# Longer lead for the edge-attribute sums: prologue order on the Vector, Tensor and Sync queues, and the strip schedule derived from it

A Trainium2 kernel in raw Bass, reviewed for correctness before it was run.

## The reference

~~~python
import numpy as np
import jax
import jax.numpy as jnp
def _softmax(x, axis=-1):
    return jax.nn.softmax(x, axis=axis)
def _gelu(x):
    return jax.nn.gelu(x, approximate=True)
def _silu(x):
    return jax.nn.silu(x)
def _sigmoid(x):
    return jax.nn.sigmoid(x)
def _layernorm(x, axis=-1, eps=1e-05):
    m = jnp.mean(x, axis=axis, keepdims=True)
    v = jnp.var(x, axis=axis, keepdims=True)
    return (x - m) / jnp.sqrt(v + eps)
def _scatter_add(tgt, idx, src, axis=0):
    return tgt.at[idx].add(src)
def _segment_sum(src, seg, n):
    return jax.ops.segment_sum(src, seg, n)
kernel_name = 'mk_gnn_preln_d1_gnn_r32_9c816e'
def setup_inputs(seed: int=0):
    np.random.seed(seed)
    _w = jnp.asarray
    def _rec_inputs():
        import jax
        import jax.numpy as jnp
        _gk = jax.random.key(seed)
        x = -0.0003713 + 1 * jax.random.normal(jax.random.fold_in(_gk, 1), (3125, 128), jnp.float32)
        _s = jax.random.randint(jax.random.fold_in(_gk, 2), (50000,), 0, 3125, jnp.int32)
        _d = jax.random.randint(jax.random.fold_in(_gk, 3), (50000,), 0, 3125, jnp.int32)
        _loop = jnp.arange(3125, dtype=jnp.int32)
        src = jnp.concatenate([_s, _d, _loop])
        dst = jnp.concatenate([_d, _s, _loop])
        _o = jnp.argsort(dst, stable=True)
        src = src[_o]
        dst = dst[_o]
        edge_attr_16 = jax.random.uniform(jax.random.fold_in(_gk, 11), (103125, 16), jnp.float32, 0.0, 1)
        return (x, src, dst, edge_attr_16)
    x, src, dst, edge_attr_16 = _rec_inputs()
    def _L0_gnn_setup():
        import jax, jax.numpy as jnp
        import numpy as np
        N_NODES = 3125
        N_EDGES = 50000
        EMB = 128
        EDGE_F = 16
        BN_EPS = 1e-05
        def _gin_conv(x, src, dst, edge_attr, w1, b1, bn_w, bn_b, w2, b2, ew, eb):
            edge_emb = edge_attr @ ew.T + eb
            n = x.shape[0]
            agg_x = jax.ops.segment_sum(x[src], dst, num_segments=n) + x
            agg_e = jax.ops.segment_sum(edge_emb, dst, num_segments=n) + eb
            h = jnp.concatenate([agg_x, agg_e], axis=1)
            h = h @ w1.T + b1
            mean = jnp.mean(h, axis=0)
            var = jnp.mean((h - mean) ** 2, axis=0)
            h = (h - mean) * jax.lax.rsqrt(var + BN_EPS) * bn_w + bn_b
            h = jax.nn.relu(h)
            return h @ w2.T + b2
        key = jax.random.key(seed)
        ks = jax.random.split(key, 12)
        s = 0.05
        x = jax.random.normal(ks[0], (N_NODES, EMB), jnp.float32)
        edge_attr = jax.random.uniform(ks[1], (N_EDGES, EDGE_F), jnp.float32)
        edge_index = jax.random.randint(ks[2], (2, N_EDGES), 0, N_NODES, jnp.int32)
        W1 = jax.random.normal(ks[3], (5, 2 * EMB, 2 * EMB), jnp.float32) * s
        B1 = jax.random.normal(ks[4], (5, 2 * EMB), jnp.float32) * s
        BNW = jax.random.uniform(ks[5], (5, 2 * EMB), jnp.float32, 0.5, 1.5)
        BNB = jax.random.normal(ks[6], (5, 2 * EMB), jnp.float32) * s
        W2 = jax.random.normal(ks[7], (5, EMB, 2 * EMB), jnp.float32) * s
        B2 = jax.random.normal(ks[8], (5, EMB), jnp.float32) * s
        EW = jax.random.normal(ks[9], (5, EMB, EDGE_F), jnp.float32) * s
        EB = jax.random.normal(ks[10], (5, EMB), jnp.float32) * s
        return {'x': x, 'edge_attr': edge_attr, 'W1': W1, 'B1': B1, 'BNW': BNW, 'BNB': BNB, 'W2': W2, 'B2': B2, 'EW': EW, 'EB': EB, 'edge_index': edge_index}
    _L0_gnn_all = _L0_gnn_setup()
    _L0_gnn_in = {k: v for k, v in _L0_gnn_all.items() if k in ('W1', 'B1', 'BNW', 'BNB', 'W2', 'B2', 'EW', 'EB')}
    del _L0_gnn_all
    return {'x': x, 'src': src, 'dst': dst, 'edge_attr_16': edge_attr_16, 'L0_gnn_W1': _L0_gnn_in['W1'], 'L0_gnn_B1': _L0_gnn_in['B1'], 'L0_gnn_BNW': _L0_gnn_in['BNW'], 'L0_gnn_BNB': _L0_gnn_in['BNB'], 'L0_gnn_W2': _L0_gnn_in['W2'], 'L0_gnn_B2': _L0_gnn_in['B2'], 'L0_gnn_EW': _L0_gnn_in['EW'], 'L0_gnn_EB': _L0_gnn_in['EB']}
def reference(x, src, dst, edge_attr_16, L0_gnn_W1, L0_gnn_B1, L0_gnn_BNW, L0_gnn_BNB, L0_gnn_W2, L0_gnn_B2, L0_gnn_EW, L0_gnn_EB):
    import jax
    import jax.numpy as jnp
    def _L0_gnn_ref(x, edge_attr, W1, B1, BNW, BNB, W2, B2, EW, EB, edge_index):
        import jax, jax.numpy as jnp
        import numpy as np
        N_NODES = 3125
        N_EDGES = 50000
        EMB = 128
        EDGE_F = 16
        BN_EPS = 1e-05
        def _gin_conv(x, src, dst, edge_attr, w1, b1, bn_w, bn_b, w2, b2, ew, eb):
            edge_emb = edge_attr @ ew.T + eb
            n = x.shape[0]
            agg_x = jax.ops.segment_sum(x[src], dst, num_segments=n) + x
            agg_e = jax.ops.segment_sum(edge_emb, dst, num_segments=n) + eb
            h = jnp.concatenate([agg_x, agg_e], axis=1)
            h = h @ w1.T + b1
            mean = jnp.mean(h, axis=0)
            var = jnp.mean((h - mean) ** 2, axis=0)
            h = (h - mean) * jax.lax.rsqrt(var + BN_EPS) * bn_w + bn_b
            h = jax.nn.relu(h)
            return h @ w2.T + b2
        src, dst = (edge_index[0], edge_index[1])
        h = x
        for l in range(5):
            h = _gin_conv(h, src, dst, edge_attr, W1[l], B1[l], BNW[l], BNB[l], W2[l], B2[l], EW[l], EB[l])
            if l < 4:
                h = jax.nn.relu(h)
        return h
    edge_index = jnp.stack([src, dst])
    h = jnp.maximum(_layernorm(x, axis=-1), 0.0)
    x = x + _L0_gnn_ref(h, edge_attr_16, L0_gnn_W1, L0_gnn_B1, L0_gnn_BNW, L0_gnn_BNB, L0_gnn_W2, L0_gnn_B2, L0_gnn_EW, L0_gnn_EB, edge_index)
    return x
_drawn_inputs = setup_inputs
def setup_inputs(seed=0):
    import zlib
    import numpy as np
    out = dict(_drawn_inputs(seed))
    spreads = {}
    factors = {}
    for name, (base, spread) in spreads.items():
        noise = np.random.default_rng([zlib.crc32(name.encode()), seed]).standard_normal(out[name].shape)
        drawn = base * np.exp(spread * noise) if base else spread * noise
        out[name] = jnp.asarray(drawn.astype(out[name].dtype))
    for name, factor in factors.items():
        out[name] = (out[name] * factor).astype(out[name].dtype)
    return out
~~~

## The kernel before

This version passed the check below.

Parts that the change does not touch are left out, as marked.

~~~python
import concourse.bass as bass
from concourse import mybir
from contextlib import ExitStack
P = 128
N_NODES, D = 3125, 128
N_EDGES, EDGE_F = 103125, 16
HID = 2 * D
LAYERS = 5
EPS = 1e-5
NODE_TILES = -(-N_NODES // P)
LAST_ROWS = N_NODES - (NODE_TILES - 1) * P
REC = 1 + EDGE_F
GW = 6
SG = 3
SC = SG * GW
COLS = 25 * 7 * SC
STRIPS = COLS // SC
GROUPS = COLS // GW
CHUNKS = 7
CW = COLS // CHUNKS
CSTRIPS = CW // SC
T = 2
WIN = T * P
STEP = 8
AW = NODE_TILES * GW
SLOTS = 2
CNT_BANKS = 3
FIRSTS = -(-N_EDGES // WIN) - 1
LIN = (FIRSTS + 1) * WIN
PAIRS = LIN + WIN
FAR = 1 << 20
GB = 106
BLOCKS = -(-GROUPS // GB)
ROW_TILES = 33
RUN = 11
TILES = ROW_TILES * NODE_TILES
STEPS = -(-(-(-N_EDGES // P)) // RUN)
DW = 40
LEAD = 2
ATTR_PARTS = ((0, 2), (2, 6), (6, 12), (12, 18), (18, 25))
DST_ROWS = (13, 12)
ORDER = -(-N_EDGES // P)
SELF_TILE = TILES
BATCH = 5
PAD_TILES = TILES + NODE_TILES
BATCHES = PAD_TILES // BATCH
UNITS = -(-NODE_TILES // 4)
UW = 4 * P
TERMS = 6
SK = TERMS * REC
PIECES = 2
LN_SCALE = 1024.0
TOP = 2.0 ** 14
ALU = mybir.AluOpType
ACT = mybir.ActivationFunctionType
F32, BF16, FP16, I32 = mybir.dt.float32, mybir.dt.bfloat16, mybir.dt.float16, mybir.dt.int32
AX = mybir.AxisListType
W1A, W2T, B1, BNW, BNB, B2 = 0, 256, 512, 514, 516, 518
WP_COLS = 646
W1B, EWB = 0, 256
MP_COLS = 256 + SK
PLUS1, S_A, S_B, M_A, M_B, EPSC, ZERO, STACK = 0, 1, 2, 3, 4, 5, 6, 8
C_COLS = STACK + SK
ds = bass.ds
STAGE, DST_AT, TAB_AT, X_AT, ATTR_AT = 616, 1640, 1706, 1772, 2028
COUNT_AT, KEYS_AT, KEYS_OUT_AT = 0, 8, 9
CHECK_AT, SUMS_AT, SQUARES_AT, SHIFT_AT, NORM_AT = 18, 7, 20, 34, 36
AGG0_AT, AGG0_SPAN = 74, 100
class Steps:
    def __init__(self, engine, sem, base=0):
        self.engine, self.sem, self.base, self.n = engine, sem, base, 0
    def then(self, ins):
        self.n += 1
        ins.then_inc(self.sem, 1)
        self.engine.wait_ge(self.sem, self.base + self.n)
def window_of(i, q):
    return P * (i // 3) + 43 * (i % 3) + 4 * q - 17
def last_step(c):
    return max(i for i in range(STEPS) if window_of(i, 0) < (c + 1) * CW)
def step_strip(i):
    return max(i - LEAD, 0)
def ln_tiles(u, at):
    return range(2 * (u - at), min(2 * (u - at) + 2, NODE_TILES)) if at <= u else ()
def diag_pieces():
    pieces = []
    for k in range(NODE_TILES):
        a, end = k * P, min((k + 1) * P, COLS)
        while a < end:
            b = min(end, (a // CW + 1) * CW)
            pieces.append((k, a, b))
            a = b
    return pieces
def agg0_steps(u):
    n = CHUNKS * NODE_TILES - NODE_TILES
    return [(j // NODE_TILES, j % NODE_TILES) for j in range(n) if AGG0_AT + j * AGG0_SPAN // n == u]
def gin_program(nc, x, first, dst_lin, pair_lin, order, dst_win, src, dst, attr, consts, wpack, mpack, out, rest_dram):
    assert COLS % CHUNKS == 0 and CW % SC == 0 and CHUNKS % 2 == 1 and UNITS % 2 == 1
    assert SG * AW <= 512 and PAD_TILES % BATCH == 0 and TILES * P >= N_EDGES and STEPS * RUN <= TILES
    with ExitStack() as whole:
        def sem(name):
            return whole.enter_context(nc.semaphore(name))
        def sb(ctx, name, shape, dt):
            return ctx.enter_context(nc.sbuf_tensor(name, shape, dt))
        banks = [whole.enter_context(nc.psum_tensor(f"bank{i}", [P, 512], F32)) for i in range(8)]
        adj_t = sb(whole, "adj", [P, NODE_TILES * COLS], BF16)
        adj = adj_t[:, :].rearrange("p (k c) -> p k c", k=NODE_TILES)
        hp_t = sb(whole, "h_pieces", [P, NODE_TILES * PIECES * D], FP16)
        hp = hp_t[:, :].rearrange("p (k s f) -> p k s f", k=NODE_TILES, s=PIECES)
        h1 = sb(whole, "h1", [P, 2, COLS], F32)
        agg0 = h1[:, 1, :]
        s6 = sb(whole, "edge_sums", [SK, COLS], BF16)
        cst = sb(whole, "const_rows", [P, C_COLS], F32)
        wp = sb(whole, "weights", [P, WP_COLS], F32)
        mp = h1[:, 0, COLS - MP_COLS:COLS]
        ident = sb(whole, "ident", [P, P], BF16)
        flag = sb(whole, "flag", [1, 1], I32)
        def units(view, u):
            return view[:, 4 * u:min(4 * u + 4, NODE_TILES)]
        def rest_view(c):
            return h1[:, 0, :].bitcast(BF16)[:, ds(c * (2 * CW), CW)]
        l_c = sem("consts_loaded")
        l_wp = sem("weights_loaded")
        l_mp = sem("edge_weights_loaded")
        hp_done = sem("h_pieces_done")
        with ExitStack() as ctx:
            key_a = sb(ctx, "key_a", [P, BLOCKS * GB, T, 2], BF16)
            off = sb(ctx, "last_column", [P, 1], F32)
# ... lines 128 to 190 left out
            attr_i = wordsf[:, :, ATTR_AT // 2:ATTR_AT // 2 + ROW_TILES * REC]
            ln_sum, ln_minus, ln_sq, ln_sd, ln_inv, ln_rstd, ln_shift = (tab[:, :, n] for n in range(7))
            assert 3 * BLOCKS + 2 + BLOCKS <= 22 and ORDER // 2 + 1 <= 2 * WIN
            s_first = sem("firsts_loaded")
            s_thr = sem("thresholds_made")
            s_lidx = sem("row_indices_made")
            s_row = [sem(f"row{b}_loaded") for b in range(BLOCKS)]
            s_start = sem("starts_made")
            s_pair = [sem(f"pairs{b}_loaded") for b in range(BLOCKS)]
            s_chain = sem("dve_chain")
            s_key = sem("keys_made")
            s_tr = sem("keys_transposed")
            s_kout = sem("keys_out")
            s_iota = sem("iotas_made")
            s_ident0 = sem("ident_zeroed")
            s_ident = sem("ident_made")
            s_tab = sem("tile_firsts_made")
            s_dst = sem("dst_loaded")
            s_order = sem("order_loaded")
            s_chk0 = sem("checks_zeroed")
            s_bad = sem("bad_counted")
            s_all = sem("bad_summed")
            s_flag = sem("flag_made")
            s_sum = sem("ln_sums")
            s_minus = sem("ln_minus_mean")
            s_attr = [sem(f"attr_rows{m}_loaded") for m in range(len(ATTR_PARTS))]
            s_x = sem("x_loaded")
            s_zero = sem("x_pad_zeroed")
            s_diag_m = sem("piece_matrices_made")
            s_oh = sem("onehots_made")
            s_cnt = sem("strip_counted")
            s_ev = sem("strip_evacuated")
            s_doh = sem("dst_onehots_made")
            s_step = sem("attr_step_summed")
            s_att = sem("attr_chunk_summed")
            s_sums = sem("attr_chunk_out")
            s_stk = sem("stack_written")
            s_pc = sem("stack_piece_out")
            s_s6 = sem("edge_sum_pieces")
            s_mv = sem("ln_moments")
            s_sd = sem("ln_deviation")
            s_sh = sem("ln_shift_made")
            s_y = sem("ln_normalised")
            s_hi = sem("ln_high_piece")
            s_own = sem("own_edges_added")
            s_agg0 = sem("first_layer_chunk")
            s_agg0_ev = sem("first_layer_chunk_out")
            cnt_ps, att_ps, stack_ps, agg0_ps = banks[0:CNT_BANKS], banks[3:5], banks[5], banks[6:8]
            PIECES_OWN = diag_pieces()
            def out_view(u):
                return adj[:, :, ds(u * SC, SC)].rearrange("p k (g m) -> p g k m", g=SG)
            def bank_view(b):
                return cnt_ps[b][:, 0:SG * AW].rearrange("p (g k m) -> p g k m", g=SG, m=GW)
            def equal(out, values, key, n, j):
                pairs = values[:, 0:n].rearrange("p (c t) -> p c t", t=2)
                return nc.vector.tensor_tensor(out.rearrange("p (j c t) -> p j c t", j=j, t=2),
                                               pairs.unsqueeze(1).to_broadcast([P, j, n // 2, 2]),
                                               key.unsqueeze(2).to_broadcast([P, j, n // 2, 2]), ALU.is_equal)
            def agg0_products(k, c, bank, stop):
                for s in range(PIECES):
                    last = nc.tensor.matmul(bank[:, 0:CW], hp[:, k, s, :], adj[:, k, ds(c * CW, CW)],
                                            start=(k == 0 and s == 0), stop=stop and s == PIECES - 1)
                return last
            def stack(w):
                return nc.tensor.matmul(stack_ps[0:SK, 0:w], cst[0:REC, STACK:STACK + SK], sums[:, 0:w],
                                        start=True, stop=True, skip_group_check=True)
            def take_off(diag, w):
                return nc.tensor.matmul(stack_ps[0:SK, 0:w], diag[:, :], piece[:, 0:w], start=False, stop=True,
                                        skip_group_check=True)
            def stacked_out(out, w):
                return nc.scalar.activation(out, stack_ps[0:SK, 0:w], ACT.Identity, bias=cst[0:SK, PLUS1:PLUS1 + 1])
            with nc.Block() as block:
                @block.sync
                def _(sp):
                    sp.dma_start(first_i, first.partition_broadcast(P)).then_inc(s_first, 16)
                    for h in range(2):
                        sp.dma_start(order_st(h), order[:, h * (ORDER // 2):(h + 1) * (ORDER // 2) + 1]).then_inc(s_order, 16)
                    at = 0
                    for h in range(2):
                        n = DST_ROWS[h] * ROW_TILES
                        sp.dma_start(dst_st(h), dst_win[:, at:at + n]).then_inc(s_dst, 16)
                        at += n
                    sp.dma_start(cst[:, :], consts).then_inc(l_c, 16)
                    def attr_rows(m):
                        a, b = ATTR_PARTS[m]
                        sp.dma_start(attr_i[:, a:b, :],
                                     attr[:, a * ROW_TILES * REC:b * ROW_TILES * REC].rearrange(
                                         "p (k x) -> p k x", k=b - a)).then_inc(s_attr[m], 16)
                    sp.wait_ge(s_row[0], 16)
                    attr_rows(0)
                    sp.wait_ge(s_pair[0], 16)
                    attr_rows(1)
                    sp.wait_ge(s_zero, 1)
                    sp.dma_start(x_st[:, 0:NODE_TILES - 1, :],
                                 x[0:(NODE_TILES - 1) * P, :].rearrange("(k p) f -> p k f", p=P)).then_inc(s_x, 16)
                    sp.dma_start(x_st[0:LAST_ROWS, NODE_TILES - 1, :],
                                 x[(NODE_TILES - 1) * P:N_NODES, :]).then_inc(s_x, 16)
                    for m in range(2, len(ATTR_PARTS)):
                        attr_rows(m)
                    sp.dma_start(wp[:, :], wpack[0]).then_inc(l_wp, 16)
                    sp.dma_start(mp, mpack[0]).then_inc(l_mp, 16)
                @block.gpsimd
                def _(pool):
                    nc.gpsimd.iota(thr[:, :], [[GW * GB, BLOCKS]], base=0, channel_multiplier=GW,
                                   allow_small_or_imprecise_dtypes=True).then_inc(s_thr, 1)
                    nc.gpsimd.memset(x_st[:, NODE_TILES - 1, :], 0.0).then_inc(s_zero, 1)
                    nc.gpsimd.memset(ident[:, :], 0.0).then_inc(s_ident0, 1)
                    nc.gpsimd.memset(ones[:, :], 1.0)
                    nc.gpsimd.iota(iota_a[:, :].rearrange("p (k m) -> p k m", m=GW), [[STEP, NODE_TILES], [1, GW]], base=0,
                                   channel_multiplier=0, allow_small_or_imprecise_dtypes=True)
                    nc.gpsimd.iota(iota_lo[:, :], [[1, P]], base=0, channel_multiplier=0,
                                   allow_small_or_imprecise_dtypes=True)
                    nc.gpsimd.iota(iota_d, [[1, DW]], base=0, channel_multiplier=0,
                                   allow_small_or_imprecise_dtypes=True).then_inc(s_iota, 1)
                    pool.wait_ge(s_ident0, 1)
                    nc.gpsimd.affine_select(out=ident[:, :], in_=ident[:, :], compare_op=ALU.not_equal, fill=1.0,
                                            base=0, pattern=[[-1, P]], channel_multiplier=1).then_inc(s_ident, 1)
                    def rows(b):
                        pool.wait_ge(s_lidx, 1 if b == 0 else 2)
                        nc.gpsimd.indirect_dma_start(row_st(b), None, dst_lin.rearrange("(r w) -> r w", w=WIN),
                                                     bass.IndirectOffsetOnAxis(row_i[0:GB, b:b + 1], 0)
                                                     ).then_inc(s_row[b], 16)
                    def pairs(b):
                        pool.wait_ge(s_start, b + 1)
                        nc.gpsimd.indirect_dma_start(pair_st(b), None, pair_lin,
                                                     bass.IndirectOffsetOnAxis(start_i[0:GB, b:b + 1], 0)
                                                     ).then_inc(s_pair[b], 16)
                    def low_piece(i):
                        pool.wait_ge(s_hi, i + 1)
                        nc.gpsimd.tensor_tensor(units(hp, i)[:, :, 1, :], units(x_st, i), units(hp, i)[:, :, 0, :],
                                                ALU.subtract).then_inc(hp_done, 1)
                    def add_own(n):
                        k, a, b = PIECES_OWN[n]
                        pool.wait_ge(s_ev, -(-b // SC))
                        nc.gpsimd.tensor_tensor(adj[:, k, a:b], adj[:, k, a:b], ident[:, a - k * P:b - k * P],
                                                ALU.add).then_inc(s_own, 1)
                    nc.gpsimd.iota(tab.rearrange("p k (r q) -> p k r q", r=3), [[P, NODE_TILES], [43, 3], [4, RUN]],
                                   base=-17, channel_multiplier=0,
                                   allow_small_or_imprecise_dtypes=True).then_inc(s_tab, 1)
                    nc.gpsimd.memset(at_least[:, :], 0.0).then_inc(s_chk0, 1)
                    rows(0)
                    pairs(0)
                    for b in range(1, BLOCKS):
                        rows(b)
                    for b in range(1, BLOCKS):
                        pairs(b)
                    n = 0
                    for u in range(STRIPS):
                        if u >= NORM_AT + 4 and (u - NORM_AT) % 4 == 0 and (u - NORM_AT) // 4 <= UNITS:
                            low_piece((u - NORM_AT) // 4 - 1)
                        while n < len(PIECES_OWN) and PIECES_OWN[n][2] <= (u + 1) * SC:
                            add_own(n)
                            n += 1
                    assert n == len(PIECES_OWN)
                    pool.wait_ge(s_own, len(PIECES_OWN))
                @block.vector
                def _(dve):
                    V = nc.vector
                    steps = Steps(dve, s_chain)
                    def dst_one_hots(i):
                        if i >= SLOTS:
                            dve.wait_ge(s_step, i - 1)
                        k, t = i // 3, (i % 3) * RUN
                        V.tensor_tensor(dst_oh[:, i % SLOTS, :].rearrange("p (q w) -> p q w", q=RUN),
                                        iota_d.unsqueeze(1).to_broadcast([P, RUN, DW]),
                                        rel_d[:, k, t:t + RUN].unsqueeze(2).to_broadcast([P, RUN, DW]),
                                        ALU.is_equal).then_inc(s_doh, 1)
                    def starts(b):
                        dve.wait_ge(s_row[b], 16)
                        steps.then(V.tensor_scalar(rel_st(b), row_st(b), thr[0:GB, b:b + 1], None, ALU.is_lt, ALU.add,
                                                   accum_out=count2[0:GB, b:b + 1]))
                        V.scalar_tensor_tensor(start_i[0:GB, b:b + 1], count1[0:GB, b:b + 1], float(WIN),
                                               count2[0:GB, b:b + 1], ALU.mult, ALU.add).then_inc(s_start, 1)
                    def keys(b):
                        dve.wait_ge(s_pair[b], 16)
                        pair = pair_st(b).rearrange("p (e c) -> p e c", c=2)
                        V.tensor_scalar(hi_st(b), pair[:, :, 0], 7, 3, ALU.logical_shift_right, ALU.logical_shift_left)
                        steps.then(V.tensor_scalar(rel_st(b), pair[:, :, 1], thr[0:GB, b:b + 1], -1.0, ALU.subtract, ALU.max))
                        V.tensor_scalar(at_least[0:GB, 2 + b:3 + b], rel_st(b)[:, WIN - 1:WIN], -float(GW), None, ALU.add)
                        V.scalar_tensor_tensor(lo_st(b), hi_st(b), -float(P // STEP), pair[:, :, 0], ALU.mult,
                                               ALU.add).then_inc(s_key, 1)
                        V.scalar_tensor_tensor(a_st(b), rel_st(b), float(GW), hi_st(b), ALU.min, ALU.add).then_inc(s_key, 1)
                    dve.wait_ge(s_first, 16)
                    dve.wait_ge(s_thr, 1)
                    steps.then(V.tensor_scalar(less_st(0), first_i[0:GB, :], thr[0:GB, 0:1], None, ALU.is_lt, ALU.add,
                                               accum_out=count1[0:GB, 0:1]))
                    V.tensor_copy(row_i[0:GB, 0:1], count1[0:GB, 0:1]).then_inc(s_lidx, 1)
                    for b in range(1, BLOCKS):
                        last = V.tensor_scalar(less_st(b), first_i[0:GB, :], thr[0:GB, b:b + 1], None, ALU.is_lt, ALU.add,
                                               accum_out=count1[0:GB, b:b + 1])
                    steps.then(last)
                    V.tensor_copy(row_i[0:GB, 1:BLOCKS], count1[0:GB, 1:BLOCKS]).then_inc(s_lidx, 1)
                    dve.wait_ge(s_order, 32)
                    dve.wait_ge(s_chk0, 1)
                    for h in range(2):
                        steps.then(V.tensor_tensor(moved, order_st(h)[:, 1:], order_st(h)[:, 0:ORDER // 2], ALU.subtract))
                        steps.then(V.tensor_scalar(moved, moved, 0.0, None, ALU.add, ALU.min,
                                                   accum_out=at_least[:, h:h + 1]))
                    starts(0)
                    dve.wait_ge(s_dst, 32)
                    dve.wait_ge(s_tab, 1)
                    at = 0
                    for h in range(2):
                        part = slice(at, at + DST_ROWS[h])
                        last = V.tensor_tensor(rel_d[:, part, :], dst_st(h).rearrange("p (k t) -> p k t", t=ROW_TILES),
                                               tab[:, part, :], ALU.subtract)
                        at += DST_ROWS[h]
                    steps.then(last)
                    steps.then(V.tensor_scalar(tab, rel_d, 0.0, None, ALU.add, ALU.max, accum_out=off[:, :]))
                    V.tensor_scalar(tab, rel_d, 0.0, None, ALU.add, ALU.min, accum_out=at_least[:, 2 + BLOCKS:3 + BLOCKS])
                    keys(0)
                    dve.wait_ge(s_iota, 1)
                    for i in range(LEAD):
                        dst_one_hots(i)
                    dve.wait_ge(l_c, 16)
                    dve.wait_ge(s_ident, 1)
                    V.tensor_scalar(diag_a[:, :], ident[0:SK, 0:SK], cst[0:SK, S_A:S_A + 1], None, ALU.mult)
                    V.tensor_scalar(diag_b[:, :], ident[0:SK, 0:SK], cst[0:SK, S_B:S_B + 1], None,
                                    ALU.mult).then_inc(s_diag_m, 1)
                    for u in range(STRIPS):
                        dve.wait_ge(s_kout, 2 * ((SG * u + SG - 1) // GB + 1))
                        if u >= SLOTS:
                            dve.wait_ge(s_cnt, u - SLOTS + 1)
                        equal(lo_oh[:, u % SLOTS, :], iota_lo, key_lo[:, SG * u:SG * u + SG].rearrange("p g j t -> p (g j) t"),
                              P, SG * T)
                        equal(a_oh[:, u % SLOTS, :], iota_a, key_a[:, SG * u:SG * u + SG].rearrange("p g j t -> p (g j) t"),
                              AW, SG * T).then_inc(s_oh, 1)
                        if u + LEAD < STEPS:
                            dst_one_hots(u + LEAD)
                        for b in range(1, BLOCKS):
                            if u == COUNT_AT + 2 * b:
                                starts(b)
                            if u == KEYS_AT + 2 * b:
                                keys(b)
                        if u == CHECK_AT:
                            dve.wait_ge(s_oh, u + 1)
                            V.tensor_reduce(worst[:, 0:1], at_least[:, :], AX.X, ALU.min)
                            steps.then(V.tensor_scalar(bad[:, 1:2], off[:, :], float(DW), None, ALU.is_ge))
                            steps.then(V.tensor_scalar(bad[:, 0:1], worst[:, 0:1], 0.0, None, ALU.is_lt))
                            V.tensor_tensor(bad[:, 2:3], bad[:, 0:1], bad[:, 1:2], ALU.add).then_inc(s_bad, 1)
                        if u == CHECK_AT + 4:
                            dve.wait_ge(s_all, 1)
                            V.tensor_scalar(flag[:, :], stack_ps[0:1, 0:1], 0.5, None, ALU.is_ge).then_inc(s_flag, 1)
                        if u == SHIFT_AT:
                            dve.wait_ge(s_sd, 1)
                            steps.then(V.reciprocal(ln_inv, ln_sd))
                            steps.then(V.tensor_scalar(ln_rstd, ln_inv, LN_SCALE, None, ALU.mult))
                            V.tensor_tensor(ln_shift, ln_minus, ln_rstd, ALU.mult).then_inc(s_sh, 1)
                @block.tensor
                def _(pe):
                    def transposes(b):
                        pe.wait_ge(s_key, 2 * b + 2)
                        if b >= 2:
                            pe.wait_ge(s_kout, 2 * b - 2)
                        bank = agg0_ps[b % 2]
                        for n, st in enumerate((lo_st(b), a_st(b))):
                            for j in range(T):
                                last = nc.tensor.matmul(bank[:, (n * T + j) * GB:(n * T + j + 1) * GB],
                                                        st[:, j * P:(j + 1) * P], ident[0:GB, 0:GB],
                                                        start=(n == 0 and j == 0), stop=True, skip_group_check=True)
                        last.then_inc(s_tr, 1)
                    def counts(u):
                        pe.wait_ge(s_oh, u + 1)
                        if u >= CNT_BANKS:
                            pe.wait_ge(s_ev, u - CNT_BANKS + 1)
                        lo, a = lo_oh[:, u % SLOTS, :], a_oh[:, u % SLOTS, :]
                        for g in range(SG):
                            for j in range(T):
                                n = g * T + j
                                last = nc.tensor.matmul(cnt_ps[u % CNT_BANKS][:, g * AW:(g + 1) * AW], lo[:, n * P:(n + 1) * P],
                                                        a[:, n * AW:(n + 1) * AW], start=(n == 0), stop=(j == T - 1),
                                                        skip_group_check=True)
                        last.then_inc(s_cnt, 1)
                    def attr_step(i):
                        pe.wait_ge(s_doh, i + 1)
                        k = i // 3
                        for m, (a, _) in enumerate(ATTR_PARTS):
                            if i == 3 * a:
                                pe.wait_ge(s_attr[m], 16)
                        for q in range(RUN):
                            t = (i % 3) * RUN + q
                            c0 = window_of(i, q)
                            for c in range(CHUNKS):
                                a, b = max(c0, c * CW), min(c0 + DW, (c + 1) * CW)
                                if a >= b:
                                    continue
                                opens = c not in begun
                                if opens:
                                    begun.add(c)
                                    if c >= 2:
                                        pe.wait_ge(s_sums, c - 1)
                                last = nc.tensor.matmul(att_ps[c % 2][0:REC, a - c * CW:b - c * CW],
                                                        attr_i[:, k, t * REC:(t + 1) * REC],
                                                        dst_oh[:, i % SLOTS, q * DW + a - c0:q * DW + b - c0],
                                                        start=opens, stop=True, skip_group_check=True)
                        last.then_inc(s_step, 1)
                        for c in range(CHUNKS):
                            if i == last_step(c):
                                pe.sem_inc(s_att, 1)
                    begun = set()
                    transposes(0)
                    for i in range(LEAD):
                        attr_step(i)
                    for u in range(STRIPS):
                        for b in range(1, BLOCKS):
                            if u == KEYS_OUT_AT + 2 * b:
                                transposes(b)
                        counts(u)
                        if u == CHECK_AT + 2:
                            pe.wait_ge(s_bad, 1)
                            nc.tensor.matmul(stack_ps[0:1, 0:1], bad[:, 2:3], ones[:, :], start=True, stop=True,
                                             skip_group_check=True).then_inc(s_all, 1)
                        if u + LEAD < STEPS:
                            attr_step(u + LEAD)
                        for c in range(CHUNKS):
                            if u == step_strip(last_step(c)) + 2:
                                pe.wait_ge(s_sums, c + 1)
                                if c >= 1:
                                    pe.wait_ge(s_s6, c)
                                if step_strip(last_step(c)) + 2 > CHECK_AT + 2:
                                    pe.wait_ge(s_flag, 1)
                                stack(CW).then_inc(s_stk, 1)
                            if u == step_strip(last_step(c)) + 4:
                                pe.wait_ge(s_diag_m, 1)
                                pe.wait_ge(s_pc, 2 * c + 1)
                                take_off(diag_a, CW).then_inc(s_stk, 1)
                            if u == step_strip(last_step(c)) + 6:
                                pe.wait_ge(s_pc, 2 * c + 2)
                                take_off(diag_b, CW).then_inc(s_stk, 1)
                        for c, k in agg0_steps(u):
                            if k == 0:
                                pe.wait_ge(s_own, sum(b <= (c + 1) * CW for _, _, b in PIECES_OWN))
                                pe.wait_ge(hp_done, UNITS)
                                if c >= 2:
                                    pe.wait_ge(s_agg0_ev, c - 1)
                            last = agg0_products(k, c, agg0_ps[c % 2], k == NODE_TILES - 1)
                            if k == NODE_TILES - 1:
                                last.then_inc(s_agg0, 1)
                    c = CHUNKS - 1
                    pe.wait_ge(s_own, len(PIECES_OWN))
                    pe.wait_ge(s_agg0_ev, c - 1)
                    for k in range(NODE_TILES):
                        last = agg0_products(k, c, agg0_ps[c % 2], k == NODE_TILES - 1)
                    last.then_inc(s_agg0, 1)
                @block.scalar
                def _(act):
                    def keys_out(b):
                        act.wait_ge(s_tr, b + 1)
                        for n, out in enumerate((key_lo, key_a)):
                            src_ps = agg0_ps[b % 2][:, n * T * GB:(n + 1) * T * GB].rearrange("p (j g) -> p g j", j=T)
                            nc.scalar.activation(out[:, b * GB:(b + 1) * GB], src_ps.unsqueeze(3).to_broadcast([P, GB, T, 2]),
                                                 ACT.Copy).then_inc(s_kout, 1)
                    def normalise(k):
                        nc.scalar.activation(x_st[:, k, :], x_st[:, k, :], ACT.Relu, bias=ln_shift[:, k:k + 1],
                                             scale=ln_rstd[:, k:k + 1]).then_inc(s_y, 1)
                    def high_piece(i):
                        act.wait_ge(s_y, min(4 * i + 4, NODE_TILES))
                        nc.scalar.activation(units(hp, i)[:, :, 0, :], units(x_st, i), ACT.Copy).then_inc(s_hi, 1)
                    def chunk_out(c):
                        act.wait_ge(s_agg0, c + 1)
                        nc.scalar.activation(agg0[:, c * CW:(c + 1) * CW], agg0_ps[c % 2][:, 0:CW],
                                             ACT.Copy).then_inc(s_agg0_ev, 1)
                    keys_out(0)
                    for u in range(STRIPS):
                        act.wait_ge(s_cnt, u + 1)
                        nc.scalar.activation(out_view(u), bank_view(u % CNT_BANKS), ACT.Copy).then_inc(s_ev, 1)
                        for b in range(1, BLOCKS):
                            if u == KEYS_OUT_AT + 2 * b:
                                keys_out(b)
                        for c in range(CHUNKS):
                            at = u - step_strip(last_step(c))
                            if at == 1:
                                act.wait_ge(s_att, c + 1)
                                if c >= 1:
                                    act.wait_ge(s_stk, 3 * c - 2)
                                nc.scalar.activation(sums, att_ps[c % 2][0:REC, 0:CW], ACT.Copy).then_inc(s_sums, 1)
                            if at == 3:
                                if c == 0:
                                    act.wait_ge(l_c, 16)
                                act.wait_ge(s_stk, 3 * c + 1)
                                stacked_out(piece, CW).then_inc(s_pc, 1)
                            if at == 5:
                                act.wait_ge(s_stk, 3 * c + 2)
                                stacked_out(piece, CW).then_inc(s_pc, 1)
                            if at == 7:
                                act.wait_ge(s_stk, 3 * c + 3)
                                stacked_out(s6[:, c * CW:(c + 1) * CW], CW).then_inc(s_s6, 1)
                        for k in ln_tiles(u, SUMS_AT):
                            if k == 0:
                                act.wait_ge(s_x, 32)
                            nc.scalar.activation(x_st[:, k, :], x_st[:, k, :], ACT.Copy, accum_out=ln_sum[:, k:k + 1]
                                                 ).then_inc(s_sum, 1)
# ... lines 583 to 638 left out
            GCHAIN = 3
            with nc.If(general > 0):
                with nc.Block() as block:
# ... lines 642 to 667 left out
                    def _(dve):
                        V = nc.vector
# ... lines 670 to 757 left out
        with ExitStack() as ctx:
# ... lines 759 to 801 left out
            BN_STEPS = 4
            WSTEPS = 16
# ... lines 804 to 820 left out
            with nc.Block() as block:
# ... lines 822 to 996 left out
                def _(dve):
                    V = nc.vector
# ... lines 999 to 1104 left out
def kernel(x, src, dst, edge_attr_16, L0_gnn_W1, L0_gnn_B1, L0_gnn_BNW, L0_gnn_BNB, L0_gnn_W2, L0_gnn_B2,
# ... lines 1106 to 1161 left out
    ins = [nc.dram_tensor(n, a.shape, mybir.dt.from_np(a.dtype), kind="ExternalInput").ap() for n, a in arrays.items()]
    out = nc.dram_tensor("out", (N_NODES, D), F32, kind="ExternalOutput").ap()
    def scratch(name, shape, dt):
        return nc.dram_tensor(name, shape, dt, kind="Internal").ap()
# ... lines 1166 to 1169 left out
~~~

## The change

The edge-attribute sums should begin while the first key block is still being gathered, so `LEAD` grows from 2 to 6. Six steps of destination one-hots and attribute matmuls then run in the prologue, which is all that the first attribute part (row groups 0 and 1) can feed. The attribute load no longer waits for the first row gather, and the one-hots move ahead of the column check and `keys(0)`. On the Tensor queue the attribute steps move ahead of `transposes(0)`, so otherwise idle time is used and the later strips carry less work.

~~~diff
--- before.py
+++ after.py
@@ -35,9 +35,9 @@
 RUN = 11
 TILES = ROW_TILES * NODE_TILES
 STEPS = -(-(-(-N_EDGES // P)) // RUN)
 DW = 40
-LEAD = 2
+LEAD = 6
 ATTR_PARTS = ((0, 2), (2, 6), (6, 12), (12, 18), (18, 25))
 DST_ROWS = (13, 12)
 ORDER = -(-N_EDGES // P)
 SELF_TILE = TILES
@@ -275,9 +275,8 @@
                         a, b = ATTR_PARTS[m]
                         sp.dma_start(attr_i[:, a:b, :],
                                      attr[:, a * ROW_TILES * REC:b * ROW_TILES * REC].rearrange(
                                          "p (k x) -> p k x", k=b - a)).then_inc(s_attr[m], 16)
-                    sp.wait_ge(s_row[0], 16)
                     attr_rows(0)
                     sp.wait_ge(s_pair[0], 16)
                     attr_rows(1)
                     sp.wait_ge(s_zero, 1)
@@ -395,14 +394,14 @@
                         last = V.tensor_tensor(rel_d[:, part, :], dst_st(h).rearrange("p (k t) -> p k t", t=ROW_TILES),
                                                tab[:, part, :], ALU.subtract)
                         at += DST_ROWS[h]
                     steps.then(last)
+                    dve.wait_ge(s_iota, 1)
+                    for i in range(LEAD):
+                        dst_one_hots(i)
                     steps.then(V.tensor_scalar(tab, rel_d, 0.0, None, ALU.add, ALU.max, accum_out=off[:, :]))
                     V.tensor_scalar(tab, rel_d, 0.0, None, ALU.add, ALU.min, accum_out=at_least[:, 2 + BLOCKS:3 + BLOCKS])
                     keys(0)
-                    dve.wait_ge(s_iota, 1)
-                    for i in range(LEAD):
-                        dst_one_hots(i)
                     dve.wait_ge(l_c, 16)
                     dve.wait_ge(s_ident, 1)
                     V.tensor_scalar(diag_a[:, :], ident[0:SK, 0:SK], cst[0:SK, S_A:S_A + 1], None, ALU.mult)
                     V.tensor_scalar(diag_b[:, :], ident[0:SK, 0:SK], cst[0:SK, S_B:S_B + 1], None,
@@ -487,11 +486,11 @@
                         for c in range(CHUNKS):
                             if i == last_step(c):
                                 pe.sem_inc(s_att, 1)
                     begun = set()
-                    transposes(0)
                     for i in range(LEAD):
                         attr_step(i)
+                    transposes(0)
                     for u in range(STRIPS):
                         for b in range(1, BLOCKS):
                             if u == KEYS_OUT_AT + 2 * b:
                                 transposes(b)
~~~

## The check

The check is the build for the chip, then a run in the instruction-level simulator with its race detector on. The run must end, and the outputs must be finite and agree with the reference within bounds. The ways it can end:

A. it passes
B. a data race: two accesses to the same memory (SBUF, PSUM or DRAM) that nothing orders, a PSUM bank conflict among them
C. a semaphore race: a wait that different increments can meet, or an increment or clear that is not ordered with a wait and can change what the wait sees
D. deadlock or hang: instructions wait on each other for ever, whether the build finds the cycle, the simulator stops, or the run times out
E. NaN or inf turns up in an output or on the way
F. wrong values: finite, but they differ from the reference by more than the check allows
G. a read of memory that was never written or still holds another tile's data, or an access out of bounds
H. the build refuses the kernel: no space, an operand or instruction that the hardware rules do not allow, or a check of the builder such as low-precision accumulation
I. the chip stops the program with an error

## The review, before the run

**Prologue, deadlock.** `dst_one_hots(i)` waits `s_step >= i - 1` for i >= 2, so the Vector queue now depends on the Tensor queue before `keys(0)`. The Tensor queue runs `attr_step(0..5)` before `transposes(0)`, and those steps need only `s_doh` and `s_attr[0]`. `s_attr[0]` comes from a Sync DMA with no wait in front of it. `starts(0)`, which feeds `s_pair[0]`, stays ahead of the one-hots. There is no cycle.

In the loop, `dst_one_hots(u + 6)` needs `s_step >= u + 5`. For u = 0 and 1 the prologue supplies it, and later trips get it from Tensor trip u - 2. Safe.

**Attribute parts.** Steps 0 to 5 use k = 0 and 1, which is part `(0, 2)`. Step 6 waits for `s_attr[1]`. Safe.

**Removed `s_row[0]` wait.** `attr_i` occupies columns 2028 to 3150 of each adjacency row. The stage (616 to 1640), dst, tab and x areas end at or before 2028. Strip writes reach 2028 only at u = 112, and the last attribute step is now at u = 67. The wait looks like DMA priority only. Part of the view setup is not shown, so a little doubt remains.

**One-hot inputs.** `rel_d` is fenced by `steps.then(last)` and `iota_d` by the moved `s_iota` wait. Overwriting `tab` later does not touch either. Safe.

**`att_ps` banks.** Chunk 2 opens at step 20, now u = 14, and needs `s_sums >= 1`, produced in ACT trip u = 5. Safe.

**`stack_ps` (bank 5): least trust.** Two users share this bank. The per-chunk stack sequence is timed by `step_strip(last_step(c))`, which moves with `LEAD`. The check matmul is timed by `CHECK_AT = 18`, which does not move.

`window_of(21, 0)` = 879 < 900 and `window_of(22, 0)` = 922, so `last_step(1)` = 21.
- With `LEAD = 2`, `step_strip` is 19. Chunk 1 stacks at u = 21, after the check matmul at u = 20, and the guard `step_strip(last_step(c)) + 2 > CHECK_AT + 2` (21 > 20) adds `pe.wait_ge(s_flag, 1)`. Chunk 0 was read out by u = 15.
- With `LEAD = 6`, `step_strip` is 15. `stack(CW)` runs at u = 17, `take_off(diag_a)` at 19 and `take_off(diag_b)` at 21. ACT reads the bank at u = 18, 20 and 22. The guard reads 17 > 20, so there is no wait for `s_flag`.

The check matmul into `stack_ps[0:1, 0:1]` at u = 20 now falls inside chunk 1's accumulation group.

At u = 20 the Tensor queue issues `counts(20)`, whose only wait on ACT is `s_ev >= 18`. It then waits for `s_bad`, already given in Vector trip 18, and writes `[0,0]`. ACT trip 20 waits `s_cnt >= 21`, evacuates the strip, waits `s_stk >= 5` (the take-off at u = 19) and reads `stack_ps[0:SK, 0:CW]`, which contains `[0,0]`. The check matmul increments only `s_all`, which that ACT read does not wait for, and the matmul waits for nothing after the read. The write and the read are unordered, on the same bank and quadrant.

A second unordered pair follows. `take_off(diag_b)` at Tensor u = 21 writes `[0,0]`, while the Vector read `V.tensor_scalar(flag[:, :], stack_ps[0:1, 0:1], ...)` at u = 22 waits only for `s_all`. ACT's read at u = 22 can also meet that Vector read in the same bank.

**Values, if the race were ignored.** The check matmul has `start=True`. By the Trainium skill's PSUM page, this clears the written bits of the whole bank on quadrant 0. `take_off(diag_b)` with `start=False` then overwrites partitions 0 to 31 instead of subtracting, so the chunk 1 edge sums in `s6` are wrong. The flag may also be read from a take-off result. With the race detector on, the unordered access should be reported first.

**Other chunks.** Chunk 0 stacks at u = 6 and its last read is at u = 11, well before 20. Chunk 2 stacks at u = 28 and waits for `s_flag`. Only chunk 1 straddles the check.

**Build and bounds.** Shapes and allocations are unchanged.

A 4%, B 80%, C 2%, D 2%, E 1%, F 9%, G 1%, H 1%, I 0%

Forecast: B.

## The result

The version failed with a data race.

~~~text
PsumBankConflict: PSUM bank conflict (core 0): Activation READ(bank5) and the earlier PE WRITE(bank5) both use PSUM bank 5, partitions 0-31, and nothing orders them: the earlier instruction is PE instruction #458 and engine Activation is only synchronized with PE instructions through #457. Two engines may not access one 2048-byte PSUM bank within the same 32-partition quadrant at the same time, reads included and whether or not their bytes overlap (here partitions 0-0 on PE and 0-101 on Activation): the bank is one single-ported RAM per partition and the hardware does not arbitrate. On trn2 the NEFF runs to completion and NRT reports TRAINIUM_NC_ERROR_TYPE_PSUM_COLLISION (NRT_EXEC_COMPLETED_WITH_ERR, code 1004), a colliding read can return corrupted data and a colliding Activation or DVE write is mostly dropped; measured for every pairing of a PE write, an Activation read or write and a DVE read or write in one block, clean across quadrants and across banks. Order the two with a semaphore wait, or put them on different banks. (neuron-cc's scheduler fences such pairs, in a pass concourse does not run; Tile serializes the accesses to each PSUM bank.)
Prior Instruction I-1698 :  PE Matmult wait:S[bad_counted]>=1 out=[dt.float32@bank5_set:[[512, 1], [1, 1]]] in=[dt.float32@ones_set:[[1, 128], [1, 1]], dt.float32@bad_set+2:[[3, 128], [1, 1]]] start_tensor_calc=True stop_tensor_calc=True tile_size=(128, 32) tile_position=(0, 0)  update:S[bad_summed]++1
Current Instruction I-4077 : ACT Activation wait:S[stack_written]>=5 out=[dt.bfloat16@h1_set+11660:[[12600, 102], [1, 450]]] in=[dt.float32@bank5_set:[[512, 102], [1, 450]], dt.float32@const_rows_set:[[110, 102], [1, 1]], 1, 0] func=ActivationFunctionType.Identity  update:S[stack_piece_out]++1
~~~

## The repair

A later version passed the same check. Against the failing version:

~~~diff
--- before.py
+++ after.py
@@ -58,19 +58,19 @@
 W1A, W2T, B1, BNW, BNB, B2 = 0, 256, 512, 514, 516, 518
 WP_COLS = 646
 W1B, EWB = 0, 256
 MP_COLS = 256 + SK
 PLUS1, S_A, S_B, M_A, M_B, EPSC, ZERO, STACK = 0, 1, 2, 3, 4, 5, 6, 8
 C_COLS = STACK + SK
 ds = bass.ds
 STAGE, DST_AT, TAB_AT, X_AT, ATTR_AT = 616, 1640, 1706, 1772, 2028
 COUNT_AT, KEYS_AT, KEYS_OUT_AT = 0, 8, 9
-CHECK_AT, SUMS_AT, SQUARES_AT, SHIFT_AT, NORM_AT = 18, 7, 20, 34, 36
+CHECK_AT, SUMS_AT, SQUARES_AT, SHIFT_AT, NORM_AT = 22, 7, 20, 34, 36
 AGG0_AT, AGG0_SPAN = 74, 100
 class Steps:
     def __init__(self, engine, sem, base=0):
         self.engine, self.sem, self.base, self.n = engine, sem, base, 0
     def then(self, ins):
         self.n += 1
         ins.then_inc(self.sem, 1)
         self.engine.wait_ge(self.sem, self.base + self.n)
 def window_of(i, q):
@@ -491,18 +491,19 @@
                         attr_step(i)
                     transposes(0)
                     for u in range(STRIPS):
                         for b in range(1, BLOCKS):
                             if u == KEYS_OUT_AT + 2 * b:
                                 transposes(b)
                         counts(u)
                         if u == CHECK_AT + 2:
                             pe.wait_ge(s_bad, 1)
+                            pe.wait_ge(s_s6, 2)
                             nc.tensor.matmul(stack_ps[0:1, 0:1], bad[:, 2:3], ones[:, :], start=True, stop=True,
                                              skip_group_check=True).then_inc(s_all, 1)
                         if u + LEAD < STEPS:
                             attr_step(u + LEAD)
                         for c in range(CHUNKS):
                             if u == step_strip(last_step(c)) + 2:
                                 pe.wait_ge(s_sums, c + 1)
                                 if c >= 1:
                                     pe.wait_ge(s_s6, c)
~~~

## Which parts matter

Each of these was run through the same check:

- only the part of the repair at lines 67 to 67 (from `CHECK_AT, SUMS_AT, SQUARES_AT, SHIFT_AT, NORM_AT = 18, 7, 20, 34, 36`) of the failing version: failed with a data race ("PsumBankConflict: PSUM bank conflict (core 0): PE WRITE(bank5) and the earlier Activation READ(bank5) both use PSUM bank 5, partitions 0-31, and nothing orders them: the earlier instruction is Activation instruction #71 and engine PE is only synchronized with Activation instructions through #67. Two engines may not access one 2048-byte PSUM bank within the same 32-partition quadrant at the same time, reads included and whether or not their bytes overlap (here partitions 0-101 on Activation and 0-0 on PE): the bank is one single-ported RAM per partition a")
- only the part of the repair at lines 500 to 500 (from `nc.tensor.matmul(stack_ps[0:1, 0:1], bad[:, 2:3], ones[:, :], start=Tr`) of the failing version: deadlocked ("DeadlockException: Deadlock detected! / simulate(): machine quiescent with 67 timeline(s) still parked — deadlock: /   core 0 I-129: parked on SemWait { wait: SyncWait { sync_type: semaphore, id: 144, ant_name: Some("strip_evacuated"), wait_mode: sem_ge_imm, wait_value: Some(22), wait_reg: None }, receive_overhead_ns: 35 }")

## Why

**The fault.** PSUM bank 5 (`stack_ps`) has two users with two independent timetables. Each chunk's stack sequence is placed by `step_strip(last_step(c))`, where `step_strip(i)` is `max(i - LEAD, 0)`. The check matmul is placed by the constant `CHECK_AT = 18`. `LEAD = 6` moved only the first.

`CW` is 450. `window_of(21, 0)` is 879 and `window_of(22, 0)` is 922, so `last_step(1)` is 21.

- Before the change, `step_strip(21)` was 19. Chunk 1 stacked at u = 21, after the check matmul at u = 20. The guard `step_strip(last_step(c)) + 2 > CHECK_AT + 2` read 21 > 20, so the stack waited for `s_flag`. Chunk 0's last ACT read was at u = 15, and `counts(20)` already waits for `s_ev >= 18`, which is ACT trip 17.
- After it, `step_strip(21)` is 15. The Tensor queue runs `stack(CW)` at u = 17 and the take-offs at u = 19 and 21. ACT reads at u = 18, 20 and 22. The guard reads 17 > 20, so it emits no wait.

The check matmul at u = 20 therefore lands inside chunk 1's group.

**The message.** In Tensor trip 20, `counts(20)` is followed directly by the check matmul. In ACT trip 20, the queue waits for `s_cnt >= 21` and then for `s_stk >= 5`, which the take-off of trip 19 supplies. It then reads `stack_ps[0:SK, 0:w]`. Its newest knowledge of the Tensor queue is thus the end of `counts(20)`, one instruction short of the check matmul. This fits "only synchronized with PE instructions through #457" against #458. The current instruction's `S[stack_written]>=5` is `3 * c + 2` at c = 1.

**The repair.** Both lines are needed, as the runs of the parts show.

`CHECK_AT = 22` puts the check matmul at u = 24, after chunk 1's last take-off in the Tensor queue. The Vector read of bank 5 that makes the flag is at u = 26. Chunk 2 (`last_step(2)` = 32) stacks at u = 28, where the guard reads 28 > 24 and waits for `s_flag`.

With that line alone, the newest ACT wait ahead of the matmul is that of `counts(24)` for `s_ev >= 22`, ACT trip 21. Chunk 1's last ACT read is in trip 22, so the same conflict appears with the order of the two accesses reversed. `pe.wait_ge(s_s6, 2)` closes it, because that read gives the second increment.

With the wait alone, it stands in Tensor trip 20. The second `s_s6` increment is in ACT trip 22, and ACT must first pass `s_cnt >= 22` in trip 21. `counts(21)` gives that, and it stands behind the Tensor wait. The printed waiter on `strip_evacuated` at 22 is downstream: strip 20's evacuation leaves that semaphore at 21.

**Cure or silence.** The pair is a cure. It moves the check out of the accumulation group as well as ordering it. A wait that only ordered the check after the trip-20 read would leave `start=True` in the middle of the group (not run).

The dropped `s_row[0]` wait, the earlier one-hots and the later `transposes(0)` are not at fault, since they stay in the version that passed.

**Not settled.** The run stopped at the first conflict. Wrong edge sums and a wrong flag are not shown by any run.

## On a chip

Yes. The Trainium skill's page "PSUM — Partial Sum Buffer" says that two engines on one bank and quadrant at the same time raise `PSUM_COLLISION`, end with status 1004 and can give wrong data to the reader. By the same page, even without an overlap in time the check matmul's `start=True` clears the written bits of bank 5 on partitions 0 to 31, so chunk 1's second take-off would overwrite most of that quadrant instead of accumulating, with no error raised.

## The review in hindsight

The review was right, and named the exact pair that the tool reported. What decided it was giving trip numbers to both users of bank 5 under the old and the new `LEAD`, then evaluating the guard: "The guard reads 17 > 20, so there is no wait for `s_flag`." It then checked whether some other semaphore ordered the two accesses, and found that the check matmul "increments only `s_all`, which that ACT read does not wait for".

One detail is too broad: that `take_off(diag_b)` "overwrites partitions 0 to 31 instead of subtracting". The check matmul also sets the bit of column 0 on that quadrant. In column 0 the take-off would therefore accumulate, on partition 0 onto the check's own result. The overwrite holds for columns 1 to 449, and the forecast did not depend on it.

## What to carry to other kernels

When a constant that shifts a schedule changes, list every trip number derived from it and every one fixed independently, and compare them for each bank they share. Evaluate conditional guards with the new numbers: a wait emitted under `if a > b` can vanish when `a` moves. Users on different engines that share a PSUM bank and quadrant need ordering in both directions, each after the other's last access, reads included, and here moving the trip alone still raced. Place such a wait only where the awaited increment does not depend on later instructions of the waiting queue, or it deadlocks as the wait alone did.
